# A change to a kernel

A Trainium2 kernel in raw Bass. Each change is traced through the code before it is run; then its result is given, and at the end why.

## The inputs

The reference program's inputs, by name, type and shape:

~~~text
x: float32 [4, 512, 128]
ctx_1024: float32 [4, 32, 128]
mask_BxSxS2_bf1: bool [4, 512, 32]
mask_BxS2_bf1: bool [4, 32]
mask_BxS2_ff1: float32 [4, 32]
L0_xattn_qkv_w: float32 [384, 128]
L0_xattn_qkv_b: float32 [384]
L0_xattn_sa_out_w: float32 [128, 128]
L0_xattn_sa_out_b: float32 [128]
L0_xattn_in_proj_w: float32 [384, 128]
L0_xattn_in_proj_b: float32 [384]
L0_xattn_mha_out_w: float32 [128, 128]
L0_xattn_mha_out_b: float32 [128]
L0_xattn_lin1_w: float32 [512, 128]
L0_xattn_lin1_b: float32 [512]
L0_xattn_lin2_w: float32 [128, 512]
L0_xattn_lin2_b: float32 [128]
L0_xattn_ln1_g: float32 [128]
L0_xattn_ln1_b: float32 [128]
L0_xattn_ln2_g: float32 [128]
L0_xattn_ln2_b: float32 [128]
L0_xattn_ln3_g: float32 [128]
L0_xattn_ln3_b: float32 [128]
L0_ffn_w_switch: float32 [128, 8]
L0_ffn_b_switch: float32 [8]
L0_ffn_w1: float32 [8, 128, 512]
L0_ffn_b1: float32 [8, 512]
L0_ffn_w2: float32 [8, 512, 128]
L0_ffn_b2: float32 [8, 128]
L1_xattn_Wq: float32 [128, 128]
L1_xattn_Wkv: float32 [128, 256]
L1_xattn_Wo: float32 [128, 128]
L1_ffn_slot_query: float32 [1, 16, 128]
L1_ffn_d_Wq: float32 [128, 128]
L1_ffn_d_Wk: float32 [128, 128]
L1_ffn_d_Wv: float32 [128, 128]
L1_ffn_d_Wo: float32 [128, 128]
L1_ffn_d_bq: float32 [128]
L1_ffn_d_bk: float32 [128]
L1_ffn_d_bv: float32 [128]
L1_ffn_d_bo: float32 [128]
L1_ffn_c_Wq: float32 [128, 128]
L1_ffn_c_Wk: float32 [128, 128]
L1_ffn_c_Wv: float32 [128, 128]
L1_ffn_c_Wo: float32 [128, 128]
L1_ffn_c_bq: float32 [128]
L1_ffn_c_bk: float32 [128]
L1_ffn_c_bv: float32 [128]
L1_ffn_c_bo: float32 [128]
L1_ffn_e_ln_g: float32 [16, 128]
L1_ffn_e_ln_b: float32 [16, 128]
L1_ffn_e_W1: float32 [16, 128, 512]
L1_ffn_e_b1: float32 [16, 512]
L1_ffn_e_Wg: float32 [16, 128, 512]
L1_ffn_e_bg: float32 [16, 512]
L1_ffn_e_W2: float32 [16, 512, 128]
L1_ffn_e_b2: float32 [16, 128]
L2_xattn_Wq: float32 [64, 128]
L2_xattn_Wk: float32 [64, 128]
L2_xattn_Wv: float32 [64, 128]
L2_xattn_Wout: float32 [128, 64]
L2_ffn_w_g: float32 [128, 8]
L2_ffn_c_fc: float32 [8, 128, 512]
L2_ffn_c_proj: float32 [8, 512, 128]
L3_xattn_wq: float32 [128, 128]
L3_xattn_bq: float32 [128]
L3_xattn_wk: float32 [128, 128]
L3_xattn_bk: float32 [128]
L3_xattn_wv: float32 [128, 128]
L3_xattn_bv: float32 [128]
L3_xattn_wo: float32 [128, 128]
L3_xattn_bo: float32 [128]
L3_ffn_router_w: float32 [8, 128]
L3_ffn_w1: float32 [8, 128, 256]
L3_ffn_b1: float32 [8, 256]
L3_ffn_w2: float32 [8, 256, 128]
L3_ffn_b2: float32 [8, 128]
~~~

## The kernel

This version passes the check below. Parts that the changes do not touch are left out, as marked.

~~~python
from contextlib import ExitStack
import numpy as np
import concourse.bass as bass
from concourse import mybir
ALU = mybir.AluOpType
ACT = mybir.ActivationFunctionType
AX = mybir.AxisListType
F32 = mybir.dt.float32
BF16 = mybir.dt.bfloat16
F32R = mybir.dt.float32r
U8 = mybir.dt.uint8
U32 = mybir.dt.uint32
P = 128
B = 4
S = 512
# ... lines 16 to 19 left out
SE = 16
# ... lines 21 to 27 left out
ATT = {
    "L0": dict(H=8, nk=NK, dh=16, scale=16 ** -0.5),
    "L1": dict(H=2, nk=NK, dh=64, scale=64 ** -0.5),
    "CB": dict(H=16, nk=SLOTS, dh=8, scale=8 ** -0.5),
    "L2": dict(H=1, nk=NK, dh=64, scale=64 ** -0.5),
    "L3": dict(H=16, nk=NK, dh=8, scale=8 ** -0.5),
}
for _a in ATT.values():
    _a["PD"] = _a["H"] * _a["dh"]
    _a["R"] = _a["H"] * _a["nk"]
    _a["RB"] = min(P, _a["R"])
    _a["G"] = _a["R"] // _a["RB"]
    _a["hb"] = _a["RB"] // _a["nk"]
# ... lines 41 to 43 left out
BY_DIM = ("L0", "CB", "L3")
BY_TOKEN = {"L0": (0, 1, 2, 3), "CB": (0, 1, 2, 3), "L3": (3,)}
def attention(n):
    a = ATT[n]
    return ([("score", n, u) for u in range(a["nu"])] + [("maxima", n)]
            + [("prob", n, g) for g in range(0, a["G"], a["at_once"])] + [("mix", n), ("turn", "mix" + n, D, None, None)])
def folded(n):
    return [("fscore", n), ("fsoft", n), ("turn", "soft", ATT[n]["H"], None, None), ("fout", n)]
def banks_used(q):
    return ATT[q[1]]["at_once"] if q[0] == "prob" else 1 if q[0] == "up" else 0
SEQ0 = [("stats", None, "x"), ("scale", "xn"), ("fuse",), ("turn", "xn", D, None, None), ("keys",), ("out", "L0so"),
        ("stats", "out", "r"), ("scale", "xn"), ("turn", "xn", D, "1", "mo"), ("heads",), ("project", "L0q"),
        *attention("L0"),
        ("out", "L0o"),
        ("stats", "out", "r"), ("scale", "xn"), ("turn", "xn", D, "2", "l2"), *[("up", f) for f in range(4)], ("down",),
        ("stats", "out", "r"), ("scale", "x3"), ("gain",), ("stats", "x3", "x"), ("scale", "xn"),
        ("turn", "xn", D, None, None), ("router", "wr0"),
        ("choose", "m0"), ("count", "m0"), ("place", "m0"), ("invert",)]
# ... lines 62 to 68 stand in the diff
SEQ3 = [("sum",), ("stats", "m2", "x"), ("scale", "xn"), ("turn", "xn", D, None, "L3"), ("project", "L3q"), *attention("L3"),
        ("out", "L3o"), ("stats", "out", "x"), ("scale", "xn"), ("turn", "xn", D, None, None), ("router", "wr3"), ("gap",), ("first",)]
AHEAD = 2 * B
LEAD = 6
# ... lines 73 to 81 left out
WHOLE_TURN = sum(q[0] == "turn" for q in SEQ0 + SEQ1 + SEQ2) - 1
LAST_TURN = sum(q[0] == "turn" for q in SEQ0 + SEQ1 + SEQ2 + SEQ3) - 1
TURNS_TO_SLOTS = sum(q[0] == "turn" for q in SEQ0 + SEQ1)
ALL_TURNS = [q[1] for q in SEQ0 + SEQ1 + SEQ2 + SEQ3 if q[0] == "turn"]
# ... lines 86 to 90 left out
def wavefront(make, seq, late=None):
    stages = [make[name](*how) if name in make else None for name, *how in seq]
# ... lines 93 to 99 left out
SQUARES = [("L0v", 128), ("L0so", 128), ("L0q", 128), ("L0k", 128), ("L0mv", 128), ("L0o", 128),
# ... lines 101 to 105 left out
           ("CBq", 128), ("CBk", 128), ("CBv", 128), ("CBo", 128),
# ... lines 107 to 121 left out
QK = SE // 4
# ... lines 123 to 125 left out
def slot_rows(a):
# ... lines 127 to 131 left out
def places(fields):
    at, out = 0, {}
# ... lines 134 to 172 left out
def build(nc, ins, out):
    ctx = ExitStack()
    with ctx:
# ... lines 176 to 211 left out
        SLOT_BUFS = 12
# ... lines 213 to 217 left out
        KB, KR, VB = {}, {}, {}
# ... lines 219 to 299 left out
        hrow = vr[:, 0, :]
        eb2 = sb("eb2", [P, D])
        oT = sb("oT", [P, B, SLOTS])
        flat = big[:, :, :, :].rearrange("p a b n -> p (a b n)")
# ... lines 304 to 310 stand in the diff
        xgT = flat[:, 1290:2570].rearrange("p (g n) -> p g n", g=2)
        xg_high = bigR[:, :, :, :].rearrange("p a b n -> p (a b n)")[:, 1290:2570].rearrange("p (g n) -> p g n", g=2)
        xg_low = xTR[:, :, :].rearrange("p a b -> p (a b)")[:, 0:1280].rearrange("p (g n) -> p g n", g=2)
        hid = flat[:, 2570:7690].rearrange("p (g f n) -> p g f n", g=2, f=4)
        yg0 = flat[:, 0:2048].rearrange("p (c d) -> p c d", c=B * C)
        yg = flat[:, 0:4096].rearrange("p (t k c d) -> p t k c d", t=B, k=2, c=C)
# ... lines 317 to 321 left out
        ps = [ctx.enter_context(nc.psum_tensor(f"ps{i}", [P, 512], F32)) for i in range(8)]
# ... lines 323 to 349 left out
        qR_ready = sem("qR_ready")
        proj_mm, proj_ready = sem("proj_mm"), sem("proj_ready")
        out_mm = sem("out_mm")
        kv_rep, k_mm, k_sb, v_mm, v_sb, kv_ready = (sem(n) for n in ("kv_rep", "k_mm", "k_sb", "v_mm", "v_sb", "kv_ready"))
# ... lines 354 to 366 left out
        kb_ready, kr_ready, b3_in, split = sem("kb_ready"), sem("kr_ready"), sem("b3_in"), sem("split")
# ... lines 368 to 370 left out
        slot_mm, slot_rows, slot_zero, e_h, e_silu, ey_use = (
            sem(n) for n in ("slot_mm", "slot_rows", "slot_zero", "e_h", "e_silu", "ey_use"))
# ... lines 373 to 379 left out
        def K(name):
            return con[:, slice(*CON_AT[name])]
        ident = K("ident")
        def bc(ap, shape, axes):
            for i in axes:
                ap = ap.unsqueeze(i)
            return ap.to_broadcast(shape)
# ... lines 387 to 389 left out
        KV = {"L0": 0, "CB": 1, "L3": 2}
# ... lines 391 to 394 left out
        def by_expert(ap):
            return ap.rearrange("p (k m) -> p k m", m=QT)[:, :, 0:P].rearrange("p k (j c) -> p k j c", c=32)[:, :, :, 0:B]
        def slot_cols(ap, order):
            return ap.rearrange(f"p (j k b) -> p {order}", j=4, b=B)
        def slot_unit(j):
            i, at = j // 3 % SLOT_BUFS, slice(512 * (j % 3), 512 * (j % 3) + 512)
# ... lines 401 to 436 left out
        def _(sp):
# ... lines 438 to 502 left out
            sp.dma_start(eb1, ins["eb1"]).then_inc(rows_eb_out, 16)
            sp.dma_start(ebg, ins["ebg"]).then_inc(rows_eb_out, 16)
# ... lines 505 to 516 left out
        def _(pe):
# ... lines 518 to 523 left out
            def turn(src, width, affine, fold):
# ... lines 525 to 529 left out
                def stage(t):
# ... lines 531 to 539 left out
                    if k == 0 and t == B - 1:
                        pe.wait_ge(k_sb, 1)
                        pe.wait_ge(v_sb, 1)
# ... lines 543 to 547 left out
            def project(name):
                k = n["turn"] - 1
                n["proj"] += 1
                w = wq[name]
                width = w.shape[1]
                def stage(t):
                    pe.wait_ge(xT_ready, turns(k, t))
                    mm(ps[2 * t + 1][0:width, :], w, xT[:, t, :], start=True, stop=True).then_inc(proj_mm, 1)
                return stage
# ... lines 557 to 574 left out
                def stage(t):
                    if f == 0:
                        pe.wait_ge(xT_ready, turns(k, t))
                        pe.wait_ge(ld_w2, 32)
                    if f >= 2:
                        pe.wait_ge(blk_sb[t], blk - 1)
                    mm(ps[2 * t + 1 - f % 2][:, :], W("L0l1")[:, cols(f)], xT[:, t, :], start=True, stop=True).then_inc(blk_mm[t], 1)
# ... lines 582 to 584 left out
                def stage(t):
                    pe.wait_ge(blk_sb[t], blk)
                    for c in range(C):
                        for f in range(4):
                            last = mm(ps[2 * t + 1][:, cols(c)], big[:, f, t, cols(c)], W("L0l2")[:, cols(f)], start=f == 0, stop=f == 3)
                    last.then_inc(out_mm, 1)
                return stage
            def score(name, u):
                a = ATT[name]
                R, H, cpu, PD = (a[i] for i in ("R", "H", "cpu", "PD"))
                proj, smax, n_att = n["proj"] - 1, n["smax"], n["att"]
# ... lines 596 to 602 stand in the diff
                            pe.wait_ge(set_up, 3)
                    if u >= 2:
                        pe.wait_ge(s_max[t], smax - 1)
                    for i in range(cpu):
                        o = ps[2 * t + u % 2][:, i * R:(i + 1) * R]
                        if name == "L3":
                            mm(o, row0_r[:, :].to_broadcast([P, P]), bc(m3r[:, t, :], [P, H, NK], [1]), start=True, stop=False)
                        last = mm(o, qR[0:PD, t, cols(u * cpu + i)], KR[name][0:PD, t, 0:R], start=name != "L3", stop=True)
                    last.then_inc(s_mm[t], 1)
                return stage
            def maxima(name):
                H, smax = ATT[name]["H"], n["smax"]
                def stage(t):
                    pe.wait_ge(s_max[t], smax)
                    for c in range(C):
                        last = nc.tensor.transpose(ps[2 * t][0:H, cols(c)], mx[:, C * t + c, 0:H], ident)
                    last.then_inc(m_turned, 1)
                n["att"] += 1
                return stage
            def prob(name, g0):
                a = ATT[name]
                RB, H, PD, m = (a[i] for i in ("RB", "H", "PD", "at_once"))
                att, blk = n["att"] - 1, n["blk"]
                n["blk"] += m
                rows = PD // a["G"]
                def stage(t):
# ... lines 629 to 634 left out
                    for g in range(g0, g0 + m):
                        mine = slice(rows * g, rows * (g + 1))
                        mm(o(g), KB[name][mine, t, g * RB:(g + 1) * RB], qT[mine, t, :], start=True, stop=False)
# ... lines 638 to 641 left out
            def mix(name):
# ... lines 643 to 649 left out
                def stage(t):
                    pe.wait_ge(kv_ready, KV[name] + 1)
# ... lines 652 to 672 left out
                def stage(t):
                    pe.wait_ge(xT_ready, turns(k, t))
                    pe.wait_ge(f_sb, 3)
                    for q in range(C):
                        c = 2 * (q % 2) + q // 2 if name == "L1" else q
                        last = mm(ps[2 * t + 1][:, R * q:R * (q + 1)], xT[:, t, cols(c)], KF[name][:, t, :], start=True, stop=True)
                    last.then_inc(s_mm[t], 1)
# ... lines 680 to 696 left out
                def stage(t):
                    pe.wait_ge(xT_ready, turns(k, t))
                    for c in range(C):
                        last = mm(ps[2 * t + 1][:, c * E:(c + 1) * E], xT[:, t, cols(c)], wr[name], start=True, stop=True)
                    last.then_inc(lg_mm, 1)
# ... lines 702 to 704 left out
                def stage(t):
                    pe.wait_ge(xT_ready, turns(k, t))
                    for c in range(C):
                        last = mm(ps[2 * t][:, cols(c)], xT[:, t, cols(c)], W("Dv"), start=True, stop=True)
                    last.then_inc(dv_mm, 1)
# ... lines 710 to 712 left out
                def stage(t):
                    if g == 0:
                        pe.wait_ge(proj_ready, 4 * proj + t + 1)
                    else:
                        pe.wait_ge(dv_sb, t + 1)
                    mm(ps[2 * t + 1 - g][:, :], qblk[:, 8 * g:8 * g + 8, :].rearrange("p h s -> p (h s)"), qT[:, t, :],
                       start=True, stop=True).then_inc(blk_mm[t], 1)
# ... lines 720 to 722 left out
                def stage(t):
                    for g in range(2):
                        pe.wait_ge(dnorm[t], g + 1)
                        for c in range(C):
                            last = nc.tensor.transpose(ps[2 * t + 1 - g][:, cols(c)], big[:, g, t, cols(c)], ident)
                        last.then_inc(dp_mm[t], 1)
                return stage
            def daverage():
                def stage(t):
                    pe.wait_ge(dp_sb[t], 2)
                    o = ps[2 * t][:, 0:2 * P]
                    for c in range(C):
                        last = mm(o, r[:, C * t + c, :], probs_T(t, c), start=c == 0, stop=c == C - 1)
                    last.then_inc(da_mm, 1)
# ... lines 737 to 754 left out
                def stage(t):
                    pe.wait_ge(idx_ready, t + 1)
                    pe.wait_ge(named_ready, t + 1)
                    for c in range(C * t, C * t + C):
                        last = mm(ps[1][:, 0:2 * E], rank_hot[:, c, :], named[:, c, :, :].rearrange("p a b -> p (a b)"),
                                  start=c == 0, stop=c == B * C - 1)
                    if t == B - 1:
                        last.then_inc(inv_mm, 1)
                return stage
            def fuse():
                def stage(t):
                    if t == 0:
                        pe.wait_ge(ld_vo, 16)
                        pe.wait_ge(ld_c, 32)
                        mm(ps[7][:, 0:D], W("L0v"), W("L0so"), start=True, stop=True)
                        mm(ps[7][:, D:2 * D], V("L0bv").to_broadcast([P, P]), W("L0so"), start=True, stop=True).then_inc(fuse_mm, 1)
                return stage
            def keys():
                def stage(t):
                    if t == 0:
                        pe.wait_ge(ld_w, 16)
                        pe.wait_ge(fused, 2)
                        prepare("L0", keys_in)
                return stage
            def sum_fetched():
                def stage(t):
                    pe.wait_ge(back[t], 16 * 2)
                    for c in range(C):
                        for q in range(2):
                            last = mm(ps[2 * t][:, cols(c)], diagonal(B * C * q + C * t + c), yg[:, t, q, c, :], start=q == 0, stop=q == 1)
                    last.then_inc(out_mm, 1)
                return stage
            make = dict(sum=sum_fetched, turn=turn, project=project, fuse=fuse, keys=keys, out=out_tokens, up=up, down=down, score=score, maxima=maxima, prob=prob,
                        mix=mix, fscore=fscore, fsoft=fsoft, fout=fout, router=router, values=values, dscore=dscore, dturn=dturn,
                        daverage=daverage, count=count, invert=invert, scale=scale)
# ... lines 790 to 804 stand in the diff
                for i, (w, m) in enumerate((("L1k", P), ("L1v", P), ("L2k", 64), ("L2v", 64))):
                    last = mm(ps[0][0:m, cols(i)], W(w), keys_in, start=True, stop=True)
                last.then_inc(f_mm, 1)
                pe.wait_ge(f_sb, 1)
# ... lines 809 to 862 left out
            def placed(name, k, loaded, bias, prepares):
                a = PLACED[name]
                nb, gb, eg, N = a["nb"], a["gb"], a["eg"], a["N"]
# ... lines 866 to 894 left out
                def hidden(i, between=None):
                    g, e = i // eg, i + a["whole"]
                    pe.wait_ge(gT_s, g0 + g + 1)
                    at = (i % eg) * a["cap"]
# ... lines 899 to 955 left out
                def stage(t):
                    pe.wait_ge(x_low, t + 1)
                    pe.wait_ge(lg_read, t + 1)
                    if t == 0:
                        pe.wait_ge(split, 16)
                    for f in range(2):
                        mix_product(0, t, f, ps[2 * t + f][:, :])
                    mix_units.append(n["h"])
                return stage
            make["first"] = first
            def mixture(w, F, loaded, bias):
# ... lines 967 to 986 left out
                def gates_turned():
                    pe.wait_ge(gate_ready, 1)
                    pe.wait_ge(y_used, 3)
                    nc.tensor.transpose(ps[6][:, 0:P], gate[:, :, :].rearrange("p a b -> p (a b)"), ident).then_inc(gT_mm, 1)
# ... lines 991 to 1002 left out
                for i in range(E * B):
# ... lines 1004 to 1007 left out
                    outputs(i)
                    if i == B - 1:
                        gates_turned()
# ... lines 1011 to 1021 stand in the diff
                        pe.wait_ge(ld_e[q % SLOT_BUFS], 48 * (q // SLOT_BUFS + 1))
                    return slot_unit(j)
                quad = lambda j: slice(32 * j, 32 * j + 32)
                for i in range(2 * SE):
                    k, gated, j = i // 8, i // 4 % 2, i % 4
                    e = 4 * k + j
                    last = mm(ps[3 + gated][quad(j), :], hTm[:, quad(e)], unit(i), start=k == 0, stop=k == QK - 1)
                    if i == 2 * SE - 1:
                        last.then_inc(slot_mm, 1)
                    elif i % 3 == 2:
                        last.then_inc(ey_use, 1)
                pe.wait_ge(slot_rows, 3)
                for f in range(4):
# ... lines 1035 to 1040 stand in the diff
                        for j in range(4):
                            last = mm(ps[5][quad(j), 0:D], uTm[:, f, quad(4 * k + j)], w[j][:, cols(f)],
                                      start=k == 0 and f == 0, stop=k == QK - 1 and f == 3)
                    last.then_inc(ey_use, 1)
                pe.wait_ge(slot_rows, 5)
                nc.tensor.transpose(ps[7][:, 0:P], orow[:, :], ident).then_inc(slot_mm, 1)
                pe.wait_ge(slot_rows, 6)
                prepare("CB", oT[:, :, :].rearrange("p b s -> p (b s)"))
            wavefront(make, SEQ0)
# ... lines 1050 to 1052 left out
            wavefront(make, SEQ1)
            slot_experts()
            wavefront(make, SEQ2)
            placed("m2", 1, ld_m2, None, ["L3"])
            keep_busy(ps[2], BUSY_RETURN)
            wavefront(make, SEQ3)
            mixture(w3, 256, ld_m3, b2_blocks)
        @block.scalar
        def _(act):
            A = nc.scalar.activation
            n = dict(turn=0, proj=0, blk=0, h=0, moe=0, norm=0, scale=0, smax=0, soft=0)
            def turn(src, width, affine, fold):
                k = n["turn"]
                n["turn"] += 1
                def stage(t):
# ... lines 1068 to 1070 left out
                    if affine:
                        A(xT[:, t, :], ps[2 * t][:, :], ACT.Identity, bias=V("b" + affine), scale=V("g" + affine)).then_inc(xT_ready, 1)
                    elif src == "soft":
                        A(big[:, 0, t, 256:256 + P * width], ps[2 * t][:, 0:P * width], ACT.Identity).then_inc(xT_ready, 1)
                    else:
                        A(xT[:, t, :], ps[2 * t][:, :], ACT.Identity).then_inc(xT_ready, 1)
                        if k == LAST_TURN:
                            A(qTR[:, t, :], ps[2 * t][:, :], ACT.Identity).then_inc(x_high, 1)
                return stage
            def project(name):
# ... lines 1081 to 1083 left out
                def stage(t):
                    act.wait_ge(proj_mm, 4 * k + t + 1)
                    A(qT[:, t, :], ps[2 * t + 1][:, :], ACT.Identity, bias=V(bias) if bias else 0.0).then_inc(proj_ready, 1)
                    if name in ("L0q", "CBq", "L3q"):
                        A(qR[:, t, :], ps[2 * t + 1][:, :], ACT.Identity,
                          bias=V(bias) if bias else 0.0).then_inc(qR_ready, 1)
                return stage
            def prob(name, g0):
# ... lines 1092 to 1095 left out
                def stage(t):
                    if name == "L3":
                        act.wait_ge(set_up, 3)
                    bias = m3c[:, t:t + 1] if name == "L3" else 0.0
                    for g in range(g0, g0 + m):
                        act.wait_ge(blk_mm[t], blk + g - g0 + 1)
                        A(big[0:RB, g, t, :], ps[2 * t + 1 - g % 2][0:RB, :], ACT.Exp, bias=bias, scale=a["scale"]).then_inc(blk_sb[t], 1)
                return stage
            def fsoft(name):
                smax, f = n["smax"], n["soft"]
                n["soft"] += 1
                def stage(t):
                    act.wait_ge(s_max[t], smax)
                    A(soft(name, t), soft(name, t), ACT.Exp, scale=ATT[name]["scale"]).then_inc(f_exp, 1)
# ... lines 1110 to 1112 left out
            def up(f):
                blk = n["blk"]
                n["blk"] += 1
                def stage(t):
                    act.wait_ge(blk_mm[t], blk + 1)
                    A(big[:, f, t, :], ps[2 * t + 1 - f % 2][:, :], ACT.Relu, bias=V("L0bl1", f)).then_inc(blk_sb[t], 1)
                return stage
            def dscore(g):
                blk = n["blk"]
                n["blk"] += 1
                def stage(t):
                    act.wait_ge(dmax[t], g + 1)
                    A(big[:, g, t, :], ps[2 * t + 1 - g][:, :], ACT.Exp, bias=dm[:, t, g:g + 1],
                      scale=ATT["CB"]["scale"], accum_out=dsum[:, t, g:g + 1]).then_inc(blk_sb[t], 1)
                return stage
            def dturn():
                def stage(t):
                    for g in range(2):
                        act.wait_ge(dp_mm[t], g + 1)
                        A(big[:, 2 + g, t, :], ps[2 * t + 1 - g][:, :], ACT.Identity).then_inc(dp_sb[t], 1)
# ... lines 1133 to 1136 left out
            def scale(where):
# ... lines 1138 to 1141 left out
                def stage(t):
                    act.wait_ge(nm_ready, 4 * k + t + 1)
                    for c in range(C * t + C - ACT_SHARE, C * t + C):
                        last = A(dst[:, c, 0:D], src[:, c, :], ACT.Identity, bias=negmean[:, c:c + 1], scale=rstd[:, c:c + 1])
                    last.then_inc(tok_act, 1)
# ... lines 1147 to 1161 stand in the diff
                n["moe"] += 1
            def whole_high():
                for t in range(B):
                    act.wait_ge(xT_ready, turns(WHOLE_TURN, t))
                    A(qTR[:, t, :], xT[:, t, :], ACT.Identity).then_inc(x_high, 1)
            def whole_expert(fn):
                for t in range(B):
                    if t >= 2:
                        act.wait_ge(gy_mm, done0["whole"] + t - 1)
                    for f in range(4):
                        act.wait_ge(h_mm, n["h"] + 1)
                        A(hid[:, t % 2, f, 0:S], ps[2 + f][:, :], fn).then_inc(h_act, 1)
                        n["h"] += 1
            def placed(name, k, fn, bias):
                a = PLACED[name]
                for i in range(a["n"]):
                    e = i + a["whole"]
                    if name == "m2" and i == 2:
                        round_keys("L3")
                    if i >= 2 or name == "m2":
                        act.wait_ge(gy_mm, done0[name] + (a["steps"] * (i - 1) if i else -1))
                    for f in range(4):
                        for j in range(a["pieces"]):
                            u = n["h"] - units0[name]
                            act.wait_ge(h_mm, n["h"] + 1)
                            A(hid[:, i % 2, f, j * a["N"]:(j + 1) * a["N"]], ps[2 + u % 4][:, 0:a["N"]], fn,
                              bias=V(bias, e * 4 + f) if bias else 0.0).then_inc(h_act, 1)
                            n["h"] += 1
            def mix_unit(e, t, f):
                act.wait_ge(h_mm, n["h"] + 1)
                bank = ps[2 * t + f] if e == 0 else ps[(2 * (e * B + t) + f) % 6]
                A(big[:, 2 * (e % 2) + f, t, :], bank[:, :], ACT.Gelu, bias=V("m3b1", 2 * e + f)).then_inc(h_act, 1)
                n["h"] += 1
            def first():
                def stage(t):
                    for f in range(2):
                        mix_unit(0, t, f)
                return stage
            make["first"] = first
            def mixture():
                for i in range(B, E * B):
                    if i == LEAD + B - 1:
                        act.wait_ge(gT_mm, 1)
                        A(gateT, ps[6][:, 0:P], ACT.Identity).then_inc(gT_sb, 1)
# ... lines 1206 to 1212 left out
            act.wait_ge(minus_half, 1)
            A(early[:, :], half[:, 0:1], ACT.Identity)
            act.wait_ge(ld_c, 32)
# ... lines 1216 to 1221 stand in the diff
            A(eg, gg, ACT.Silu).then_inc(e_silu, 1)
            round_keys("CB")
            wavefront(make, SEQ2)
# ... lines 1225 to 1228 left out
            wavefront(make, SEQ3)
# ... lines 1230 to 1232 left out
        def _(dve):
            v = nc.vector
            n = dict(chain=0, out=0, smax=0, att=0, lg=0, norm=0, fold=0, two=0, mix=0, soft=0)
# ... lines 1236 to 1242 left out
            def stats(added, dst):
                n["norm"] += 1
                fold, out_k = n["fold"], n["out"]
# ... lines 1246 to 1248 left out
                def stage(t):
                    tt = chunks(t)
                    if fold:
                        dve.wait_ge(res_ready, 4 * (fold - 1) + t + 1)
# ... lines 1253 to 1303 left out
            def score(name, u):
                a = ATT[name]
                R, H, cpu = (a[i] for i in ("R", "H", "cpu"))
                n["smax"] += 1
                smax = n["smax"]
                def stage(t):
                    dve.wait_ge(s_mm[t], smax)
                    c0 = C * t + u * cpu
                    src = ps[2 * t + u % 2][:, 0:cpu * R].rearrange("p (c h k) -> p c h k", c=cpu, h=H)
                    v.tensor_reduce(mx[:, c0:c0 + cpu, 0:H], src, AX.X, ALU.max).then_inc(s_max[t], 1)
                return stage
            def maxima(name):
                H, att = ATT[name]["H"], n["att"]
                n["att"] += 1
                def stage(t):
                    dve.wait_ge(m_turned, 4 * att + t + 1)
                    v.tensor_copy(mT[0:H, t, :], ps[2 * t][0:H, :]).then_inc(mT_ready, 1)
                return stage
            def fscore(name):
                n["smax"] += 1
                smax, H = n["smax"], ATT[name]["H"]
                def stage(t):
# ... lines 1326 to 1331 left out
                    v.tensor_tensor(soft(name, t), soft(name, t), bc(top, [P, C, H, NK], [3]), ALU.subtract).then_inc(s_max[t], 1)
                return stage
            def fsoft(name):
                f, H = n["soft"], ATT[name]["H"]
                n["soft"] += 1
                def stage(t):
                    dve.wait_ge(f_exp, 4 * f + t + 1)
                    total = rs[:, chunks(t), 0:H]
                    link(v.tensor_reduce(total, soft(name, t), AX.X, ALU.add))
                    link(v.reciprocal(total, total))
                    v.tensor_tensor(soft(name, t), soft(name, t), bc(total, [P, C, H, NK], [3]), ALU.mult).then_inc(tok_ready, 1)
                return stage
            def mix(name):
                att, k = n["att"] - 1, n["mix"]
                n["mix"] += 1
                fold = n["fold"]
                G, hb, dh, H = (ATT[name][i] for i in ("G", "hb", "dh", "H"))
                turn_k = MIX_TURN[name]
                def by_token(t):
                    if name == "L0":
                        dve.wait_ge(res_ready, 4 * (fold - 1) + t + 1)
# ... lines 1353 to 1387 left out
                def stage(t):
                    dve.wait_ge(dv_mm, t + 1)
                    v.tensor_copy(r[:, chunks(t), :], ps[2 * t][:, :].rearrange("p (c d) -> p c d", c=C)).then_inc(dv_sb, 1)
                return stage
            def dscore(g):
                blk = dblk0 + g
                def stage(t):
                    dve.wait_ge(blk_mm[t], blk + 1)
                    link(v.tensor_reduce(dm[:, t, g:g + 1], ps[2 * t + 1 - g][:, :], AX.X, ALU.max))
                    v.tensor_scalar(dm[:, t, g:g + 1], dm[:, t, g:g + 1], -ATT["CB"]["scale"], None, ALU.mult).then_inc(dmax[t], 1)
# ... lines 1398 to 1400 left out
                def stage(t):
                    for g in range(2):
                        dve.wait_ge(blk_sb[t], dblk0 + g + 1)
                        link(v.reciprocal(drs[:, t, g:g + 1], dsum[:, t, g:g + 1]))
                        v.tensor_scalar(big[:, g, t, :], big[:, g, t, :], drs[:, t, g:g + 1], None, ALU.mult).then_inc(dnorm[t], 1)
# ... lines 1406 to 1417 left out
            def first_largest(src, dst, kk):
# ... lines 1419 to 1421 left out
                link(v.tensor_tensor(gt[:, kk, :], gt[:, kk, :], bc(K("first"), [P, m, E], [1]), ALU.mult))
                link(v.tensor_reduce(gs[:, kk], gt[:, kk, :], AX.X, ALU.max))
                v.tensor_tensor(dst, gt[:, kk, :], bc(gs[:, kk], [P, m, E], [2]), ALU.is_equal).then_inc(oh_ready, 1)
            def places(counted, kk, capacity, base):
# ... lines 1426 to 1429 left out
                link(v.tensor_tensor(g, counted, bc(K(base), [P, m, E], [1]), ALU.add))
# ... lines 1431 to 1434 left out
                def stage(t):
                    first_largest(lg[:, chunks(t), :], oh[:, chunks(t), :], chunks(t))
# ... lines 1437 to 1460 left out
            def prepared(name):
                a = ATT[name]
                k = KV[name]
# ... lines 1464 to 1470 stand in the diff
                    v.tensor_scalar(o, i_, V(b), None, ALU.add).then_inc(k_sb, 1)
                else:
                    v.tensor_copy(o, i_).then_inc(k_sb, 1)
                dve.wait_ge(v_mm, k + 1)
                RB, PD = a["RB"], a["PD"]
                o = vr[0:RB, :, 0:PD]
                i_ = ps[vb_][0:RB, 0:B * PD].rearrange("p (b d) -> p b d", b=B)
                b = {"L0": "L0mvb", "L3": "L3vb", "CB": "CBvb"}.get(name)
                if b:
                    v.tensor_tensor(o, i_, bc(ROW(b)[0:RB, :], [RB, B, PD], [1]), ALU.add).then_inc(v_sb, 1)
                else:
                    v.tensor_copy(o, i_).then_inc(v_sb, 1)
            def fuse():
                def stage(t):
                    if t == 0:
                        dve.wait_ge(fuse_mm, 1)
                        v.tensor_tensor(W("L0v"), ps[7][:, 0:D], ident, ALU.add).then_inc(fused, 1)
                        dve.wait_ge(ld_r0, 16)
                        v.tensor_tensor(ROW("so_b"), ROW("so_b"), ps[7][:, D:2 * D], ALU.add).then_inc(fused, 1)
                return stage
            def keys():
                def stage(t):
                    if t == 0:
                        dve.wait_ge(ld_r, 32)
                        prepared("L0")
# ... lines 1496 to 1502 stand in the diff
                        v.tensor_copy(tri[:, :], K("tri"))
                        v.tensor_copy(ones[:, :], K("ones"))
                return stage
            make = dict(choose=choose, place=place, stats=stats, scale=scale, turn=turn, score=score, maxima=maxima, fscore=fscore, fsoft=fsoft, router=router,
                        values=values, dscore=dscore, dnorm=normed, daverage=daverage, mix=mix, fuse=fuse, keys=keys, heads=heads)
            def fold_keys():
# ... lines 1509 to 1513 left out
                for c in range(2):
                    v.tensor_tensor(vf_t["L1"][:, :, c, :, :], bc(part(1, P), [P, B, 2, NK], [2]),
                                    bc(K("L1_dim"), [P, B, 2, NK], [1, 3]), ALU.mult)
# ... lines 1517 to 1522 left out
            def folded_values():
                dve.wait_ge(f_mm, 3)
                v.tensor_copy(VF["L1"][:, :, :], ps[3][:, :].rearrange("p (b d) -> p b d", b=B))
                for c in range(2):
                    i = v.tensor_scalar(VF["L2"][:, :, D * c:D * c + D], ps[4][:, :].rearrange("p (b d) -> p b d", b=B),
                                        K("parity")[:, c:c + 1], None, ALU.mult)
                i.then_inc(f_sb, 1)
            def slot_queries():
                dve.wait_ge(dq_mm, 1)
                link(v.tensor_scalar(dqT[:, :], ps[2][:, 0:SLOTS], V("Dbq"), None, ALU.add))
                v.tensor_tensor(qblk[:, :, :], bc(dqT[:, :], [P, SE, SLOTS], [1]), bc(K("CB_dim"), [P, SE, SLOTS], [2]),
                                ALU.mult).then_inc(qblk_ready, 1)
            def set_masks():
# ... lines 1536 to 1541 left out
                v.tensor_copy(row0_r[:, :], ident[:, 0:1])
                v.tensor_scalar(m3r[:, :, :], mask3[:, :, :], -1.0, 1e4 / ATT["L3"]["scale"], ALU.add, ALU.mult).then_inc(set_up, 1)
# ... lines 1544 to 1556 left out
            def evacuate(name, k):
                a = PLACED[name]
                nb_, gb_, eg = a["nb"], a["gb"], a["eg"]
                g0 = 0 if name == "m0" else PLACED["m0"]["groups"]
                def group(g):
                    dve.wait_ge(gT_m, g0 + g + 1)
                    if g >= 2:
                        dve.wait_ge(h_mm, units0[name] + 4 * a["pieces"] * eg * (g - 1))
# ... lines 1565 to 1573 left out
                    if name == "m2":
                        number = xg[:, g % 2, 0:gb_ * (D + 1)].rearrange("p (b d) -> p b d", d=D + 1)[:, :, D]
                        at = 40 + (a["whole"] + g) * gb_
# ... lines 1577 to 1627 left out
            wavefront(make, SEQ0, "mix")
# ... lines 1629 to 1638 left out
            wavefront(make, SEQ1)
            dve.wait_ge(slot_mm, 1)
# ... lines 1641 to 1644 left out
            dve.wait_ge(o_rstd, 1)
            link(v.tensor_scalar(hrow, orow[:, :], mv[:, 0, 0:1], rstd[:, 0:1], ALU.subtract, ALU.mult))
            link(v.tensor_tensor(hrow, hrow, lng[:, :], ALU.mult))
# ... lines 1648 to 1654 stand in the diff
            v.tensor_tensor(gg, ps[4][:, :], ebg, ALU.add).then_inc(e_h, 1)
            dve.wait_ge(e_silu, 2)
            v.tensor_tensor(uu, eu, eg, ALU.mult).then_inc(slot_rows, 1)
            dve.wait_ge(slot_mm, 4)
            dve.wait_ge(slot_zero, 2)
            for f in range(4):
                i = v.tensor_copy(by_expert(uTm[:, f, :]), slot_cols(ps[6][:, cols(f)], "k j b")[:, 0:QK, :, :])
            i.then_inc(slot_rows, 1)
            dve.wait_ge(ey_use, EY_ALL)
            link(v.tensor_tensor(orow[:, :], orow[:, :], ps[5][:, 0:D], ALU.add))
            v.tensor_tensor(orow[:, :], orow[:, :], eb2[:, :], ALU.add).then_inc(slot_rows, 1)
            dve.wait_ge(slot_mm, 5)
            v.tensor_copy(oT[:, :, :].rearrange("p b (k j) -> p b k j", j=4),
                          slot_cols(ps[7][:, 0:P], "b k j")[:, :, 0:QK, :]).then_inc(slot_rows, 1)
            prepared("CB")
            wavefront(make, SEQ2, "mix")
# ... lines 1671 to 1722 left out
        def _(pool):
            g_ = nc.gpsimd
            heads_in = keys_in.rearrange("p (b k) -> p b k", b=B)
            n = dict(norm=0, chain=0, turn=0, scale=0)
            residual = []
# ... lines 1728 to 1731 left out
            def rstd_of(rows, t, width, done):
                tt = slice(C * t, C * t + width)
                link(g_.tensor_scalar(rstd[0:rows, tt], mv[0:rows, tt, 1], EPS, None, ALU.add))
                g_.tensor_tensor(rstd[0:rows, tt], rstd[0:rows, tt], half[0:rows, 0:width], ALU.pow).then_inc(done, 1)
            def stats(added, dst):
                n["norm"] += 1
                k = n["norm"]
                def stage(t):
# ... lines 1740 to 1742 left out
                    g_.tensor_scalar(rstd[:, tt], mv[:, tt, 1], EPS, None, ALU.add).then_inc(pool_chain, 1)
                    g_.tensor_scalar(negmean[:, tt], mv[:, tt, 0], -1.0, None, ALU.mult)
                    pool.wait_ge(pool_chain, n["chain"])
                    g_.tensor_tensor(rstd[:, tt], rstd[:, tt], half[:, :], ALU.pow).then_inc(rstd_ready[t], 1)
                    pool.wait_ge(rstd_ready[t], k)
                    g_.tensor_tensor(negmean[:, tt], negmean[:, tt], rstd[:, tt], ALU.mult).then_inc(nm_ready, 1)
# ... lines 1749 to 1773 left out
            def gain():
                k = n["scale"] - 1
                def stage(t):
                    pool.wait_ge(x3_dve, t + 1)
                    pool.wait_ge(tok_act, 4 * k + t + 1)
                    tt = slice(C * t, C * t + C)
                    g_.tensor_tensor(xn[:, tt, :], xn[:, tt, :], bc(ROW("g3"), [P, C, D], [1]), ALU.mult).then_inc(x3_gain, 1)
                return stage
            def up(f):
# ... lines 1783 to 1786 left out
                def stage(t):
                    tt = slice(C * t, C * t + C)
                    g_.tensor_tensor(x[:, tt, :], x[:, tt, :], bc(ROW("b3"), [P, C, D], [1]), ALU.add).then_inc(b3_in, 1)
# ... lines 1790 to 1794 left out
                def stage(t):
                    if t == 0:
                        pool.wait_ge(loaded, 32 * E)
                    for e in (2 * t, 2 * t + 1):
                        link(g_.tensor_copy(w1_high[mix][:, e, :], w[:, e, 0:width]))
                        g_.tensor_tensor(w1_low[mix][:, e, :], w[:, e, 0:width], w1_high[mix][:, e, :].bitcast(F32),
                                         ALU.subtract).then_inc(split, 1)
                return stage
            def router(name):
                if name != "wr3":
                    return None
                def stage(t):
                    pool.wait_ge(x_high, B + t + 1)
                    g_.tensor_tensor(xnR[:, t, :], xT[:, t, :], qTR[:, t, :].bitcast(F32), ALU.subtract).then_inc(x_low, 1)
                return stage
            def choose(name):
                def stage(t):
                    pool.wait_ge(oh_ready, t + 1)
                    tt = slice(C * t, C * t + C)
                    g_.tensor_tensor(named[:, tt, :, :], bc(oh[:, tt, :], [P, C, 2, E], [2]),
                                     bc(K("pair")[:, 2 * C * t:2 * C * t + 2 * C].rearrange("p (c j) -> p c j", j=2), [P, C, 2, E], [3]),
                                     ALU.mult).then_inc(named_ready, 1)
                return stage if name == "m0" else None
            def gather():
                pool.wait_ge(rows_ready, 1)
                pool.wait_ge(rows_eb_out, 16 * B)
                for e in range(E):
                    g_.indirect_dma_start(out=xg0[:, e, :], out_offset=None, in_=row_d,
# ... lines 1823 to 1826 left out
            def send(name, j):
                g_.indirect_dma_start(out=tok_d[name], out_offset=bass.IndirectOffsetOnAxis(ap=to_slot[:, j:j + 1], axis=0),
# ... lines 1829 to 1834 left out
                def stage(t):
                    if t == 0:
                        pool.wait_ge(cleared, 48)
                    pool.wait_ge(idx_ready, 4 * k + t + 1)
                    for c in range(C * t, C * t + C):
                        send(name, c)
                return stage
            def repeat(name, keys):
                a = ATT[name]
                k = KV[name]
                if k >= 1:
                    pool.wait_ge(v_mm, k)
                g_.tensor_copy(rep[:, :, 0:a["RB"]].rearrange("p b (h k) -> p b h k", h=a["hb"]),
                               bc(keys, [P, B, a["hb"], a["nk"]], [2])).then_inc(kv_rep, 1)
            def keys_by_heads(name):
                a = ATT[name]
                k = KV[name]
# ... lines 1852 to 1861 stand in the diff
                PD, H, RB, G, dh = (a[i] for i in ("PD", "H", "RB", "G", "dh"))
                pool.wait_ge(v_sb, k + 1)
                sel = K(name + "_sel")[0:RB, :]
                over = lambda ap: ap.rearrange("p b (g h d) -> p (b g) h d", h=a["hb"], d=dh)
                if name == "L3":
                    link(g_.tensor_tensor(over(VB[name]), over(vr[:, :, :]), bc(sel, [P, B * G, a["hb"], dh], [1, 3]), ALU.mult))
                    for b in BY_TOKEN["L3"]:
                        g_.tensor_copy(VZ[name][:, VZ_AT[name](b), :, 0:32], VB[name][:, b, :].rearrange("p (g n) -> p g n", g=G))
                else:
                    for b in range(B):
                        g_.tensor_tensor(VZ[name][:, b, :, 0:a["hb"] * dh].rearrange("p g (h d) -> p g h d", h=a["hb"]),
                                         vr[:, b, :].rearrange("p (g h d) -> p g h d", g=G, h=a["hb"]), bc(sel, [P, G, a["hb"], dh], [1, 3]), ALU.mult)
                nz = VZ[name].shape[1]
                g_.tensor_copy(VZ[name][:, :, :, a["hb"] * dh:], bc(sel, [P, nz, G, a["hb"]], [1, 1])).then_inc(kv_ready, 1)
            def by_heads(name):
# ... lines 1877 to 1889 stand in the diff
                a = PLACED[name]
                for i in range(a["n"]):
                    for b in range(a["nb"]):
                        pool.wait_ge(gy_sb, done0[name] + i * a["nb"] + b + 1)
                        at = (40 if seen else 0) + (i + a["whole"]) * a["nb"] + b
                        g_.indirect_dma_start(out=res_d[name], out_offset=bass.IndirectOffsetOnAxis(ap=dest[:, at:at + 1], axis=0),
                                              in_=ysb[:, i % 2, cols(b)], in_offset=None, bounds_check=a["ranks"] * B * S - 1,
                                              oob_is_err=False).then_inc(gy_st[i % 2], 16)
            g_.memset(zero[:, 0:D], 0.0)
            g_.memset(zero[:, D:D + 1], SKIP).then_inc(zeroed, 1)
            g_.memset(attT[:, :], 0.0).then_inc(zeroed, 1)
            g_.memset(half[:, :], -0.5).then_inc(minus_half, 1)
            pool.wait_ge(minus_half, 1)
            pool.wait_ge(ld_c, 32)
            repeat("L0", heads_in)
            wavefront(make, SEQ0)
            gather()
            deliver("m0", 0)
            wavefront(make, SEQ1)
            pool.wait_ge(turned, turns(TURNS_TO_SLOTS - 1, B - 1))
            g_.memset(hTm[:, :], 0.0).then_inc(slot_zero, 1)
            pool.wait_ge(o_var, 1)
            rstd_of(P, 0, 1, o_rstd)
            pool.wait_ge(slot_rows, 1)
            g_.memset(uTm[:, :, :], 0.0).then_inc(slot_zero, 1)
            pool.wait_ge(slot_rows, 6)
            repeat("CB", oT[:, :, :])
            by_heads("CB")
            repeat("L3", heads_in)
            wavefront(make, SEQ2)
# ... lines 1920 to 1923 left out
            by_heads("L3")
            deliver("m2", 1)
            wavefront(make, SEQ3)
# ... lines 1927 to 1991 left out
~~~

## The check

Each version is built for the chip and then run in the instruction-level simulator with its race detector on. The run must end, and the outputs must be finite and agree with the reference within bounds. A version can fail by a data race, a semaphore race, a deadlock, NaN or inf, wrong values, a read of memory that it has not written, or a refusal by the build. The simulator fills memory that was never written with NaN and refuses most reads of bytes that still belong to an earlier tile.

## Change 1, to the kernel above

~~~diff
--- before.py
+++ after.py
@@ -62,7 +62,7 @@
 SEQ1 = [("stats", "m0", "x"), ("scale", "xn"), ("turn", "xn", D, None, None), *folded("L1"),
         ("stats", "out2", "x"), ("scale", "xn"), ("turn", "xn", D, None, "CB"), ("project", "Dk"), ("values",),
         ("dscore", 0), ("dscore", 1), ("dnorm",), ("dturn",), ("daverage",)]
-SEQ2 = [("project", "CBq"), *attention("CB"), ("out", "CBo"),
+SEQ2 = [*attention("CB"), ("out", "CBo"),
         ("stats", "out", "x"), ("scale", "xn"), ("turn", "xn", D, None, None), *folded("L2"),
         ("stats", "out2", "x"), ("scale", "xs"), ("turn", "xs", D, None, None), ("router", "wr2"),
         ("choose", "m2"), ("count", "m2"), ("place", "m2")]
@@ -304,7 +304,7 @@
         neg_in = flat[0:16, 0:NEG_N]
         hTm = xn[:, 0:8, :].rearrange("p a b -> p (a b)")[:, 0:QK * QT]
         uTm = flat[:, 0:4 * QK * QT].rearrange("p (f n) -> p f n", f=4)
-        uu, gg, eu, eg, eb1, ebg = (flat[:, 4096 + 512 * j:4608 + 512 * j] for j in range(6))
+        uu, gg, eu, eg, eb1, ebg = (flat[:, at:at + 512] for at in (4096, 4608, 5120, 5632, 2560, 3072))
         xg0 = flat[:, 0:E * D].rearrange("p (b d) -> p b d", d=D)
         found = gt[:, 0:2, :].rearrange("p a b -> p (a b)")
         xg = flat[:, 0:1290].rearrange("p (g n) -> p g n", g=2)
@@ -596,7 +596,10 @@
                 n["smax"] += 1
                 def stage(t):
                     if u == 0:
-                        pe.wait_ge(kr_ready, KV[name] + 1)
+                        pe.wait_ge(kr_ready, B * KV[name] + t + 1)
+                        if name == "CB" and t == B - 1:
+                            pe.wait_ge(k_sb, KV[name] + 1)
+                            pe.wait_ge(v_sb, KV[name] + 1)
                         pe.wait_ge(proj_ready, 4 * proj + t + 1)
                         pe.wait_ge(qR_ready, 4 * n_att + t + 1)
                         if name == "L3":
@@ -790,15 +793,18 @@
             def prepare(name, keys):
                 a = ATT[name]
                 k = KV[name]
-                pe.wait_ge(kv_rep, k + 1)
-                kb_, vb_ = (6, 7) if name == "L0" else (0, 1)
+                if name != "CB":
+                    pe.wait_ge(kv_rep, k + 1)
+                kb_, vb_ = (0, 1) if name == "L3" else (6, 7)
                 mm(ps[kb_][0:a["PD"], 0:B * a["nk"]], W(name + "k"), keys, start=True, stop=True).then_inc(k_mm, 1)
+                if name == "CB":
+                    pe.wait_ge(kv_rep, k + 1)
                 wv = W("L0mv") if name == "L0" else W(name + "v")
                 for b in range(B):
                     last = mm(ps[vb_][0:a["RB"], b * a["PD"]:(b + 1) * a["PD"]], rep[:, b, 0:a["RB"]], wv,
                               start=True, stop=True)
                 last.then_inc(v_mm, 1)
-                if name != "L0":
+                if name == "L3":
                     pe.wait_ge(k_sb, k + 1)
                     pe.wait_ge(v_sb, k + 1)
             def fold_weights():
@@ -1011,11 +1017,16 @@
                     if i != B and i + LEAD < E * B:
                         units.append(hidden(i + LEAD))
             def slot_experts():
+                queries = project("CBq")
+                queries(0)
                 pe.wait_ge(att_ready, B)
                 mm(ps[0][:, 0:D], attT[:, :], W("Do"), start=True, stop=True).then_inc(slot_mm, 1)
+                for t in range(1, B):
+                    queries(t)
                 pe.wait_ge(slot_rows, 1)
-                nc.tensor.transpose(ps[1][:, 0:P], hrow, ident).then_inc(slot_mm, 1)
+                nc.tensor.transpose(ps[2][:, 0:P], hrow, ident).then_inc(slot_mm, 1)
                 pe.wait_ge(slot_rows, 2)
+                pe.wait_ge(qR_ready, B + 2)
                 def unit(j):
                     q = j // 3
                     if j % 3 == 0:
@@ -1035,6 +1046,7 @@
                     last = nc.tensor.transpose(ps[6][:, cols(f)], uu[:, cols(f)], ident)
                 last.then_inc(slot_mm, 1)
                 pe.wait_ge(slot_rows, 4)
+                pe.wait_ge(qR_ready, 2 * B)
                 for k in range(QK):
                     w = [unit(2 * SE + 4 * k + j) for j in range(4)]
                     for f in range(4):
@@ -1147,15 +1159,20 @@
                 return stage
             def round_keys(name):
                 a = ATT[name]
-                act.wait_ge(kb_ready, KV[name] + 1)
-                A(KR[name][0:a["PD"], :, :], KB[name][0:a["PD"], :, :], ACT.Identity).then_inc(kr_ready, 1)
-            def heads():
+                if name == "CB":
+                    for t in range(B):
+                        act.wait_ge(kb_ready, B * KV[name] + t + 1)
+                        A(KR[name][0:a["PD"], t, :], KB[name][0:a["PD"], t, :], ACT.Identity).then_inc(kr_ready, 1)
+                    return
+                act.wait_ge(kb_ready, B * KV[name] + B)
+                A(KR[name][0:a["PD"], :, :], KB[name][0:a["PD"], :, :], ACT.Identity).then_inc(kr_ready, B)
+            def keys():
                 def stage(t):
                     if t == B - 1:
                         round_keys("L0")
                 return stage
             make = dict(stats=stats, scale=scale, turn=turn, project=project, prob=prob, up=up, dscore=dscore, dturn=dturn, score=counted, fscore=counted, fsoft=fsoft)
-            make["heads"] = heads
+            make["keys"] = keys
             def chances():
                 act.wait_ge(gate_e, n["moe"] + 1)
                 A(ga[:, :, :], ga[:, :, :], ACT.Exp).then_inc(gate_ep, 1)
@@ -1216,6 +1233,9 @@
             wavefront(make, SEQ0)
             placed("m0", 0, ACT.Relu, "m0b1")
             wavefront(make, SEQ1)
+            queries = project("CBq")
+            for t in range(B):
+                queries(t)
             act.wait_ge(e_h, 1)
             A(eu, uu, ACT.Silu).then_inc(e_silu, 1)
             act.wait_ge(e_h, 2)
@@ -1464,7 +1484,7 @@
                 dve.wait_ge(k_mm, k + 1)
                 if k >= 1:
                     dve.wait_ge(kv_ready, k)
-                kb_, vb_ = (6, 7) if name == "L0" else (0, 1)
+                kb_, vb_ = (0, 1) if name == "L3" else (6, 7)
                 o, i_ = kts[0:a["PD"], 0:B * a["nk"]], ps[kb_][0:a["PD"], 0:B * a["nk"]]
                 b = {"L0": "L0bk", "L3": "L3bk", "CB": "CBbk"}.get(name)
                 if b:
@@ -1496,7 +1516,7 @@
                 return stage
             def heads():
                 def stage(t):
-                    if t == B - 1:
+                    if t == 1:
                         v.memset(neg[:, :].bitcast(F32), 0.0).then_inc(set_up, 1)
                         dve.wait_ge(set_up, 1)
                         v.tensor_copy(neg[0:16, :], neg_in).then_inc(set_up, 1)
@@ -1648,7 +1668,7 @@
             v.tensor_tensor(hrow, hrow, lnb[:, :], ALU.add).then_inc(slot_rows, 1)
             dve.wait_ge(slot_mm, 2)
             dve.wait_ge(slot_zero, 1)
-            v.tensor_copy(by_expert(hTm), slot_cols(ps[1][:, 0:P], "k j b")[:, 0:QK, :, :]).then_inc(slot_rows, 1)
+            v.tensor_copy(by_expert(hTm), slot_cols(ps[2][:, 0:P], "k j b")[:, 0:QK, :, :]).then_inc(slot_rows, 1)
             dve.wait_ge(slot_mm, 3)
             dve.wait_ge(rows_eb_out, EB_IN)
             v.tensor_tensor(uu, ps[3][:, :], eb1, ALU.add).then_inc(e_h, 1)
@@ -1852,10 +1872,9 @@
                 PD, H, nk = (a[i] for i in ("PD", "H", "nk"))
                 pool.wait_ge(k_sb, k + 1)
                 for b in range(B):
-                    i = g_.tensor_tensor(KB[name][0:PD, b, :].rearrange("p (h k) -> p h k", h=H),
+                    g_.tensor_tensor(KB[name][0:PD, b, :].rearrange("p (h k) -> p h k", h=H),
                                      bc(kts[0:PD, b * nk:(b + 1) * nk], [PD, H, nk], [1]),
-                                     bc(K(name + "_dim")[0:PD, :], [PD, H, nk], [2]), ALU.mult)
-                i.then_inc(kb_ready, 1)
+                                     bc(K(name + "_dim")[0:PD, :], [PD, H, nk], [2]), ALU.mult).then_inc(kb_ready, 1)
             def values_by_heads(name):
                 a = ATT[name]
                 k = KV[name]
@@ -1877,13 +1896,18 @@
                 keys_by_heads(name)
                 values_by_heads(name)
             def heads():
-                return residual.pop()
+                fold = residual.pop()
+                def stage(t):
+                    if t == 0:
+                        values_by_heads("L0")
+                    fold(t)
+                return stage
             def project(name):
                 return residual.pop() if name in ("Dk", "L3q") else None
             def keys():
                 def stage(t):
                     if t == 0:
-                        by_heads("L0")
+                        keys_by_heads("L0")
                 return stage
             make = dict(keys=keys, heads=heads, project=project, gain=gain, choose=choose, place=place, stats=stats, scale=scale, turn=turn, up=up, maxima=maxima, router=router)
             def deliver(name, seen):
~~~

### Trace

1. The hunks in order.
- SEQ2 loses `("project", "CBq")`.
- `eb1`, `ebg` move from flat 6144 and 6656 to 2560 and 3072; `uu, gg, eu, eg` stay.
- PE `score` waits `kr_ready` per token, and for CB at t=3 also `k_sb`, `v_sb`.
- PE `prepare`: CB uses banks 6, 7; its key matmul precedes the `kv_rep` wait; only L3 keeps the trailing waits.
- `slot_experts`: the CBq projection moves in, the hrow transpose goes from ps[1] to ps[2], two `qR_ready` waits are added.
- ACT: `round_keys` counts per token, L0's moves from stage heads to keys, and `queries` follows SEQ1.
- DVE: same bank choice, `heads` body at t=1, hrow read from ps[2].
- Pool: `kb_ready` increments per b; L0 values move from keys to heads.

2. Numbering of the projection. PE `project` takes `k = n["turn"] - 1` and bumps `n["proj"]`; `slot_experts()` runs between SEQ1 and SEQ2, so both have the values they had as SEQ2's first entry. ACT calls `project("CBq")` after SEQ1, the same place in its order. `score` for CB is constructed later and finds `proj` = CBq. DVE's table has no project, and Pool's returns None for CBq, so neither loses work. Constants built from the sequences in left-out lines count turns where visible, and no turn moved.

3. Are banks 1, 3, 5, 7 free for the queries? dturn puts transposes in `ps[2 * t + 1 - g]`, and `daverage` on PE waits `dp_sb[t]` >= 2 for every t before its products. ACT has then read all odd banks. `queries(0)` on ps[1] is safe even before `att_ready`. Banks 3, 5, 7 follow.

4. Does the new qT overwrite the Dk projection while dscore reads it? ACT's dscore waited `dmax[t]`, which DVE raises after `blk_mm[t]` for g=0 and 1, hence after PE read `qT[:, t, :]`. The Trainium skill states ACT's queue is strict FIFO, and these are completion semaphores. The query evacuations come after in ACT's order.

5. Slot experts' banks. ps[0] and ps[2] held daverage output, released by `att_ready` >= 4. DVE reads ps[2] after `slot_mm` 2, matching the transpose's new bank. ps[3] holds query 1: `pe.wait_ge(qR_ready, B + 2)` = 6, that is L0's 4 plus t=0 and 1; the qR read is ACT's second on that bank. ps[4] held daverage t=2, released. ps[6] likewise, t=3. ps[5] (query 2) and ps[7] (query 3) come after `qR_ready` 8. Each reuse is ordered, and no two engines meet in one bank.

6. Can the query move deadlock? ACT waits `proj_mm` for four tokens before `e_h`. PE issues t=0 at once and t=1..3 after `att_ready`, which DVE raises from its daverage. DVE there needs PE's `da_mm`, not ACT's later work. PE's 6 and 8 need only ACT's queries. No cycle.

7. CB `prepare`. `mm(ps[6][0:128, 0:64]...)` reads oT after `slot_rows` 6; ps[6] was read by DVE before `slot_rows` 4, and ps[7] before 6. The key product does not read `rep`; the value product does, and the `kv_rep` >= 2 wait stands before it. DVE's `(0, 1) if name == "L3" else (6, 7)` agrees.

8. The removed trailing waits protected the two evacuated banks. CB has R=256, so two chunks per bank and two score units: u=0 writes ps[2t], u=1 ps[2t+1]. Tokens 0..2 use banks 0..5. Token 3 reaches ps[6] first at u=0, where `k_sb` >= 2 and `v_sb` >= 2 are awaited; ps[7] and later stages of t=3 follow on the same queue. Banks 0..5 themselves were released by `slot_rows` 1, 2, 3, 5 and `qR_ready` 8.

9. Counts of `kb_ready`: L0 brings 4, CB 8, L3 12. ACT waits 4 for L0, 5..8 for CB, 12 for L3. `kr_ready`: L0 adds 4 at once, CB one at a time to 8, L3 adds 4 to 12. Score waits 1..4, 5..8, 9..12. CB at t=0 waits 5, met only by CB's first. One writer each, so no foreign increment meets a wait. The amount 4 on a compute instruction is new; the Trainium skill states compute semaphores go by 1, against DMA's 16, without saying a larger step is refused. This stays a small doubt about the build.

10. Cycle in CB keys? PE score 5 ← ACT rounds token 0 ← Pool key product ← `k_sb` 2 ← DVE after `k_mm` 2 and `kv_ready` 1. Pool's `repeat("CB")` precedes and needs `v_mm` 1. Closed.

11. L0 earlier rounding. ACT at stage keys (index 4), t=3, waits `kb_ready` 4; Pool issues those at keys t=0, after `k_sb` 1 from DVE's keys t=0, fed by PE's `prepare`. All sit at wave 4 against ACT's 7. Values wait until Pool's heads t=0, with its own `v_sb` wait and `kv_ready` afterwards; PE's mix still waits `kv_ready`. `residual.pop()` still happens at construction. vr has no visible writer between.

12. DVE `heads` at t=1: the set-up chain is unchanged, only two waves earlier. No load wait stands inside it, so `neg_in` rests on an earlier DVE wait, `dve.wait_ge(ld_r, 32)` in DVE's keys.

13. The moved rows. uTm: offsets 32j+4k+b give QT=132, so it ends at 4*4*132 = 2112; eb1 begins at 2560, ebg ends at 3584, uu begins at 4096. No overlap among these. The new place is `big[:, 1, 1..2, :]`, last used by dscore g=1, dnorm, and the dturn transposes of tokens 1 and 2; the old place `big[:, 3, 0..1, :]` was read by daverage of tokens 0 and 1. Does SP's unchanged wait cover the new readers? A wait on all of daverage covers them, since PE issues dturn for every token before daverage's last. A wait on token 1's average alone covers token 2's transpose, which falls in the same wave, only if PE issues that transpose first. The wait is in left-out lines and cannot be settled. DVE's reads keep `rows_eb_out` and finish before `slot_rows` 3, ahead of CB's probabilities.

14. Weighing. Banks, counts and queue order close in print. The residual exposure is a data race on eb1 and ebg if SP's wait does not cover the transposes of tokens 1 and 2, then the increment of 4. The riskiest visible access is ps[6] and ps[7] at CB's token 3, closed by the `k_sb` and `v_sb` waits at u=0. The forecast is a pass.

Verdict before the run: it passes the check (chance of passing: 69 in 100).

### Result

The version passed the check. It also gave the right result on a Trainium2 chip.

## Why change 1 passed

A near version failed with a data race:

~~~text
PsumBankConflict: PSUM bank conflict (core 0): PE WRITE(ps1) and the earlier Activation READ(ps1) both use PSUM bank 1, partitions 0-31, and nothing orders them: the earlier instruction is Activation instruction #183 and engine PE is only synchronized with Activation instructions through #181.
Prior Instruction I-3483 : ACT Activation out=[dt.float32r@bigR_set+6144:[[8192, 128], [1, 512]]] in=[dt.float32@ps1_set:[[512, 128], [1, 512]], dt.float32@col_set+12:[[210, 128], [1, 1]], 1, 0] func=ActivationFunctionType.Identity  update:S[qR_ready]++1
[cut]
~~~

From that version to this one:

~~~diff
--- before.py
+++ after.py
@@ -1025,6 +1025,7 @@
                     queries(t)
                 pe.wait_ge(slot_rows, 1)
-                nc.tensor.transpose(ps[1][:, 0:P], hrow, ident).then_inc(slot_mm, 1)
+                nc.tensor.transpose(ps[2][:, 0:P], hrow, ident).then_inc(slot_mm, 1)
                 pe.wait_ge(slot_rows, 2)
+                pe.wait_ge(qR_ready, B + 2)
                 def unit(j):
                     q = j // 3
@@ -1046,4 +1047,5 @@
                 last.then_inc(slot_mm, 1)
                 pe.wait_ge(slot_rows, 4)
+                pe.wait_ge(qR_ready, 2 * B)
                 for k in range(QK):
                     w = [unit(2 * SE + 4 * k + j) for j in range(4)]
@@ -1667,5 +1669,5 @@
             dve.wait_ge(slot_mm, 2)
             dve.wait_ge(slot_zero, 1)
-            v.tensor_copy(by_expert(hTm), slot_cols(ps[1][:, 0:P], "k j b")[:, 0:QK, :, :]).then_inc(slot_rows, 1)
+            v.tensor_copy(by_expert(hTm), slot_cols(ps[2][:, 0:P], "k j b")[:, 0:QK, :, :]).then_inc(slot_rows, 1)
             dve.wait_ge(slot_mm, 3)
             dve.wait_ge(rows_eb_out, EB_IN)
~~~

Moving the CBq projection into `slot_experts` leaves queries in ps[1], ps[3], ps[5] and ps[7], each read by Activation twice: for qT, then for qR. The expert work reuses banks while those reads may still be pending.

The near version transposed `hrow` into ps[1]. Its message names PE WRITE(ps1) against Activation #183, which reads ps1 and updates `qR_ready`, with PE synchronized only through #181. The PE instruction is cut, so the `hrow` transpose is the likely writer. `slot_rows` >= 1 comes from DVE's normalization and does not follow that qR read.

In the passing version the transpose and DVE's copy use ps[2], whose daverage content DVE took before `att_ready` reached B. `pe.wait_ge(qR_ready, B + 2)`, 4 + 2 = 6, then covers the qR reads of ps[1] and ps[3] before the products in `ps[3 + gated]`. `pe.wait_ge(qR_ready, 2 * B)`, 8, covers ps[5] and ps[7] before the down products and the `orow` transpose. Activation's strict FIFO, a skill-page rule, makes these counts follow token order. The message supplies the deciding rule: two engines on one bank need an ordering. Removing one wait alone was not run.

The trace in hindsight. Step 5 decided it: 6 releases query 1's bank before the first slot products, 8 releases queries 2 and 3. Step 5 notes ps[2] is free but does not say that ps[1] still holds query 0, the near version's conflict. Step 13 rested on SP's left-out wait, and step 11's wave numbers and step 12's load order on left-out lines. The pass settles, for this version, that SP's refill raised no race and that an increment of 4 is accepted; the chip run separately gave the right result. Step 13 did not give the likely reason for moving the rows: the message puts query 0's qR at offset 6144 of bigR, eb1's old offset, if bigR shares that memory.

To carry over. When a projection is issued earlier, list every evacuation of its PSUM banks, including a second read by the same engine, and check that each later PE reuse is ordered after the last one, here by a wait on its semaphore.
